# A change to a kernel

A Trainium2 kernel in raw Bass. Each change is traced through the code before it is run; then its result is given, and at the end why.

## The inputs

From the reference program:

~~~python
kernel_name = 'mk_gnn_resnorm_d2_gnn_r64_b82a0f'
~~~

The reference program's inputs, by name, type and shape:

~~~text
x: float32 [100000, 64]
src: int32 [25000]
dst: int32 [25000]
edge_type_50: int32 [25000]
L0_gnn_W1: float32 [64, 64]
L0_gnn_b1: float32 [64]
L0_gnn_W2: float32 [64, 64]
L0_gnn_b2: float32 [64]
L0_gnn_gamma: float32 [64]
L0_gnn_beta: float32 [64]
L0_gnn_eps: float32 [1]
L1_gnn_w0_rel: float32 [50, 4, 16, 16]
L1_gnn_w0_root: float32 [64, 64]
L1_gnn_b0: float32 [64]
L1_gnn_w1_rel: float32 [50, 4, 16, 16]
L1_gnn_w1_root: float32 [64, 64]
L1_gnn_b1: float32 [64]
L1_gnn_w2_rel: float32 [50, 64, 64]
L1_gnn_w2_root: float32 [64, 64]
L1_gnn_b2: float32 [64]
~~~

## The kernel

This version passes the check below. Parts that the changes do not touch are left out, as marked.

~~~python
import numpy as np
import concourse.bass as bass
from concourse import mybir
from contextlib import ExitStack
F32 = mybir.dt.float32
BF16 = mybir.dt.bfloat16
I32 = mybir.dt.int32
F16 = mybir.dt.float16
ALU = mybir.AluOpType
ACT = mybir.ActivationFunctionType
AX = mybir.AxisListType
N, E, D, R = 100000, 25000, 64, 50
L = 3
P = 128
T = 8
TE = -(-E // (P * T)) * T
EP = P * TE
PE_FULL = E // TE
GE = TE // T
TS = -(-(E // P + R) // T) * T
NS = P * TS
GS = TS // T
ROWS = P * T
GD_FULL = N // ROWS
REST = (N - GD_FULL * ROWS) // T
GD = GD_FULL + 1
U = 4
W = T * D
REC = 4
WD = D + REC
BIG = 1 << 23
BINS = 10
DIGIT = 5
RADIX = 1 << DIGIT
PASSES = -(-(N - 1).bit_length() // DIGIT)
HALF = TS // 2
EPS = 1e-5
SHORT = T
HT = T // 2
HW = HT * D
SU = 3
XB = 8
BLOCK = 1024
BLOCKS = -(-N // BLOCK)
RING = 4
def pairs(n):
    return [list(range(i, min(i + 2, n))) for i in range(0, n, 2)]
SLOT_STEPS = pairs(GS)
SUM_STEPS = pairs(GE)
STEPS = len(SLOT_STEPS) + len(SUM_STEPS)
MIXED = L * STEPS
DENSE_ONLY = GD - MIXED
FIRST = dict(dense=MIXED, mix=0)
COUNTED = [("node", g) for g in range(GD)] + [("base", g) for g in range(GE)] + [("sum", g) for g in range(GE)]
ROUNDS = [COUNTED[i:i + SU] for i in range(0, len(COUNTED), SU)]
FREE_ROUNDS = (GD + GE) // SU
EARLY_ROUNDS = 22
LEAD = GE
QUART = TS // 4
HOT_PER_ROUND = 8
HOT_ROUNDS = -(-TE // HOT_PER_ROUND)
assert ROWS == BLOCK and BLOCKS <= P and (GD + GE) % SU == 0
assert EARLY_ROUNDS < HOT_ROUNDS < FREE_ROUNDS <= EARLY_ROUNDS + GE + 4
assert PE_FULL * TE == E and REST * T + GD_FULL * ROWS == N and HALF <= P and DENSE_ONLY > 0
def iters(n, u):
    return -(-n // u)
def width(stage):
    return 2 if stage == "mix" else U
def norm_round(stage, i, us):
    return i * width(stage) + us[0][0] if stage in ("mix", "fin", "edge") else i
def norm_cols(us):
    return slice(us[0][0] * T, us[0][0] * T + T * len(us))
def per_buffer(n, u, k):
    return (n - k + u - 1) // u
class Signals:
    def __init__(self, make, plan):
        self.sem, self.base = {}, {}
        for name, uses in plan.items():
            self.sem[name] = make(name)
            done = 0
            for stage, count in uses:
                self.base[name, stage] = done
                done += count
    def at(self, name, stage, count):
        return self.base[name, stage] + count
def rounds(eng, n, u, body, last=P):
    full, rest = divmod(n, u)
    if not rest and last != P:
        full, rest = full - 1, u
    for i in range(full):
        body(i, [(k, P) for k in range(u)])
    if rest:
        body(full, [(k, P if k < rest - 1 else last) for k in range(rest)])
def build(nc, x, src, dst, etype, W1, b1, W2, b2, gamma, beta, eps, w0_rel, w0_root, b0, w1_rel,
          w1_root, c1, w2_rel, w2_root, c2, out):
    ctx = ExitStack()
    with ctx:
        def sb(name, shape, dt=F32):
            return ctx.enter_context(nc.sbuf_tensor(name, shape, dt))
        def dram(name, shape, dt=F32):
            return nc.dram_tensor(name, shape, dt, kind="Internal").ap()
        def sem(name):
            return ctx.enter_context(nc.semaphore(name))
# ... lines 104 to 117 left out
        before = sb("before", [P, P])
# ... lines 119 to 179 left out
        orow = [sb(f"orow{u}", [P, W]) for u in range(U)]
        ybn = sb("ybn", [P, len(COUNTED) * 6])
        mom = sb("mom", [P, 2, D])
        sums = sb("sums", [P, 12])
        st = sb("st", [P, U * T, 6])
        lns = sb("lns", [P, 6, U * T])
        lnb = sb("lnb", [P, U * T])
        st2 = sb("st2", [P, U * T, 6])
        lns2 = sb("lns2", [P, 6, U * T])
        lnb2 = sb("lnb2", [P, U * T])
# ... lines 190 to 217 left out
        bank = [ctx.enter_context(nc.psum_tensor(f"bank{k}", [P, 512], F32)) for k in range(8)]
# ... lines 219 to 233 left out
        def edge_rows(a, g, n=1):
            return a.rearrange("(p t) d -> p (t d)", p=P)[:, bass.ds(g * W, W)]
        def node_rows(a, g, p):
            if p != P:
                return a[GD_FULL * ROWS:N, :].rearrange("(p j) d -> p (j d)", j=T)
            return a[0:GD_FULL * ROWS, :].rearrange("(g p j) d -> g p (j d)", p=P, j=T)[bass.ds(g, 1)] \
                .rearrange("o p w -> (o p) w")
        def hidden_rows(a, g):
            return a[g * P:(g + 1) * P, :]
        def slot_view(l, g):
            return slot_rows[l].rearrange("(p t) w -> p t w", p=P)[:, g * T:(g + 1) * T, 0:D]
        def slot_tile(b):
            return wide_flat[b][:, 0:W].rearrange("p (t d) -> p t d", d=D)
        def record_view(g):
            return slot_rows[0].rearrange("(p t) w -> p (t w)", p=P)[:, bass.ds(g * T * WD, T * WD)]
# ... lines 249 to 257 left out
        }
        size = dict(edge=2 * GE, dense=DENSE_ONLY, mix=MIXED, fin=GE)
        def in_turn(stages):
            return [s for s in size if s in stages or (s == "mix" and "dense" in stages)]
        def uses(stage, u):
            return per_buffer(size[stage], width(stage), u) if u < width(stage) else 0
        def is_dst(u):
            return 1 - u % 2
        def norms(stage):
            return size[stage] if stage in ("mix", "fin", "edge") else iters(size[stage], U)
# ... lines 268 to 287 left out
        SG = Signals(sem, plan)
        S, at = SG.sem, SG.at
        def free(name, stage, i, u):
            return at(name, stage, U - width(stage) + i * width(stage) + u + 1)
        def nth(name, stage, i, u):
            return at(name, stage, i * width(stage) + u + 1)
        def nth_after_free(name, stage, i, u):
            return at(name, stage, U + i * width(stage) + u + 1)
# ... lines 296 to 328 left out
        base_ready, base_relu = sem("base_ready"), sem("base_relu")
        base_out = [sem(f"base_out{h}") for h in range(2)]
        pre_turned, pre_copied, pre_rows = (sem("pre_" + k) for k in ("turned", "copied", "rows"))
        next_w = sem("next_weights")
        open_got, open_fixed, open_put = sem("open_got"), sem("open_fixed"), sem("open_put")
        got = [sem(f"msgs_got{h}") for h in range(RING)]
        joined, added = sem("rows_joined"), sem("chunk_added")
        dst_in, dst_out = sem("dst_rows_in"), sem("dst_rows_out")
        RADIX_STEPS = 2 + 2 * RADIX // 8 + 3 + 1 + 6 + 5 * RADIX // 8 - 1 + 2
        DV = {}
        WTS = 16 * 31
        NEXT_W = (0, 6, 7)
        def slot_no_of(l, j):
            return l * GS + j
        def chunk_of(l, g):
            return l * GE + g
        def dst_bank(g, k):
            return bank[4 + 2 * (g % 2) + k]
        def nth_use(n, ring):
            return n // ring + 1
        def dense_at(d):
            return d // 2, [(d % 2, P)]
        def stat_no(r, u):
            return r * SU + u
        def stat_rows(kind, g):
            return REST if (kind, g) == ("node", GD - 1) else P
        def hidden_before(n, u):
            return sum(1 for m in range(u, n, SU) if COUNTED[m][0] != "base")
        HID_STORES = [hidden_before(len(COUNTED), u) for u in range(SU)]
        def hot_tiles(r):
            return range(r * HOT_PER_ROUND, min((r + 1) * HOT_PER_ROUND, TE))
        COUNT_ALL = len(COUNTED)
        block = ctx.enter_context(nc.Block())
        @block.vector
        def _(dve):
            steps = [0]
            def step(ins, name=None):
                steps[0] += 1
                ins.then_inc(s_dve, 1)
                dve.wait_ge(s_dve, steps[0])
                if name:
                    DV[name] = steps[0]
            tt, ts, stt, scan = dve.tensor_tensor, dve.tensor_scalar, dve.scalar_tensor_tensor, dve.tensor_tensor_scan
            dve.sem_inc(S["v_ready"], U)
            dve.sem_inc(S["v2_ready"], U)
            dve.sem_inc(S["v_final"], U)
            dve.memset(const[:, 0:1], EPS / 4)
            dve.memset(const[:, 1:2], EPS)
            dve.memset(pick3[:, :], 0.0)
            for k in range(L + 1):
                ins = dve.memset(bias3[k][:, :], 0.0)
            step(ins, "consts")
            for k in range(3):
                ins = dve.memset(pick3[32 * k:32 * k + 1, :], 1.0)
            step(ins)
            hotv = hot.rearrange("p (r t) -> p r t", t=TE)
            cumv = cum.rearrange("p (r t) -> p r t", t=TE)
            def mark(step, keyf, c, nb, n=P):
                step(tt(hotv[0:n, 0:nb], keyf[0:n, :].unsqueeze(1).to_broadcast([n, nb, TE]),
                        bins[0:n, c * nb:(c + 1) * nb].unsqueeze(2).to_broadcast([n, nb, TE]), ALU.is_equal))
            def count(step, keyf, total, nb, n=P):
                for c in range(total // nb):
                    mark(step, keyf, c, nb, n)
                    lo = c * nb * TE
                    step(scan(cum[0:n, lo:lo + nb * TE], ones[0:n, 0:1].to_broadcast([n, nb * TE]), hot[0:n, 0:nb * TE],
                              0.0 if c == 0 else cum[0:n, lo - 1:lo], ALU.mult, ALU.add))
                dve.memset(excl[0:n, 0:1], 0.0)
                step(dve.tensor_copy(endv[0:n, 0:total], cumv[0:n, 0:total, TE - 1]))
                step(dve.tensor_copy(excl[0:n, 1:total], endv[0:n, 0:total - 1]))
                step(tt(tot[0:n, 0:total], endv[0:n, 0:total], excl[0:n, 0:total], ALU.subtract))
            def place(step, keyf, total, nb, n=P):
                for c in range(total // nb):
                    mark(step, keyf, c, nb, n)
                    part = cumv[0:n, c * nb:(c + 1) * nb, :]
                    step(tt(part, part, off[0:n, c * nb:(c + 1) * nb].unsqueeze(2).to_broadcast([n, nb, TE]), ALU.add))
                    step(tt(part, part, hotv[0:n, 0:nb], ALU.mult))
                    step(dve.tensor_reduce((slotf if c == 0 else tmpf)[0:n, :], part.rearrange("p r t -> p t r"), AX.X, ALU.add))
                    if c:
                        step(tt(slotf[0:n, :], slotf[0:n, :], tmpf[0:n, :], ALU.add))
            dve.wait_ge(s_fill, 5)
            dve.wait_ge(s_idx, 16 * 7)
            step(tt(tmpf[:, :], dprev[:, :], dsti[:, :], ALU.is_gt))
            step(dve.tensor_reduce(out_of_order[:, :], tmpf[:, :], AX.X, ALU.max), "order_seen")
            dve.wait_ge(s_pe, 1)
            step(ts(unsorted[:, :], bank[0][0:1, 0:1], 1.0, None, ALU.min), "order_known")
            flag = dve.value_load(unsorted[0:1, 0:1], min_val=0, max_val=1)
            with dve.If(flag > 0):
                n = PE_FULL
                dve.tensor_copy(edge_s[0:n, :, 0], srci[0:n, :])
                dve.tensor_copy(edge_s[0:n, :, 1], dsti[0:n, :])
                dve.tensor_copy(edge_s[0:n, :, 2], reli[0:n, :])
                dve.tensor_copy(edge_s[0:n, :, 3], dsti[0:n, :]).then_inc(s_q["step"], 1)
                dve.wait_ge(s_q["step"], 1)
                with dve.Fori(0, PASSES) as k:
                    done = [0]
                    def link(ins):
                        done[0] += 1
                        ins.then_inc(s_q["step"], 1)
                        dve.wait_ge(s_q["step"], k * RADIX_STEPS + done[0] + 1)
# ... lines 428 to 512 left out
            def agg_group(g):
                return agg[:, g * W:(g + 1) * W]
            def stat_round(r):
                for u, (kind, g) in enumerate(ROUNDS[r]):
                    n = stat_no(r, u)
                    if kind == "node":
# ... lines 519 to 521 left out
                    dve.wait_ge(st_in[b], 16 * nth_use(n, XB))
                    if kind == "sum":
                        stt(rows[:, :], rows[:, :], eps1[:, 0:1], agg_group(g), ALU.mult, ALU.add).then_inc(st_mask, 1)
                        dve.wait_ge(st_mask, g + 1)
                    rv = rows[:, :].rearrange("p (t d) -> p t d", d=D)
                    tt(rv, rv, late, ALU.mult).then_inc(st_x0, 1)
                if r < HOT_ROUNDS:
                    for t in hot_tiles(r):
# ... lines 530 to 532 left out
                        ts(hot_lo[t % 4], iota_lo[:, :], block_lo[:, t:t + 1], None, ALU.is_equal).then_inc(hot_made, 1)
                for u, (kind, g) in enumerate(ROUNDS[r]):
                    n = stat_no(r, u)
                    dve.wait_ge(st_y, n + 1)
# ... lines 537 to 579 left out
            def carry_rows(use, turn):
                dve.wait_ge(S["end_turned"], at("end_turned", use, 1))
                dve.tensor_copy(endT[:, :], bank[turn][0:D, 0:P]).then_inc(S["carry_step"], 1)
                dve.wait_ge(S["carry_step"], at("carry_step", use, 1))
                scan(carT[:, 1:P + 1], akT[:, :], endT[:, :], 0.0, ALU.mult, ALU.add).then_inc(S["carry_step"], 1)
                dve.wait_ge(S["carry_turned"], at("carry_turned", use, 1))
                dve.tensor_copy(carry[:, :], bank[turn + 1][:, 0:D]).then_inc(S["carry_step"], 1)
                dve.wait_ge(S["carry_step"], at("carry_step", use, 3))
# ... lines 588 to 603 left out
            add_carry("neigh", vr[2])
            for r in range(FREE_ROUNDS, len(ROUNDS)):
                stat_round(r)
            dve.wait_ge(st_done, COUNT_ALL)
            for k, (a, b) in enumerate(((0, GD), (GD, GD + GE), (GD + GE, COUNT_ALL))):
                ins = dve.bn_aggr(sums[:, 2 * k:2 * k + 2], ybn[:, a * 6:b * 6])
            for k, n in enumerate((N // 2, -EP // 2, EP // 2)):
                ins = dve.memset(share[:, :, k:k + 1], float(n))
            step(ins)
# ... lines 613 to 639 left out
            def layer_norm(*a):
                norm_stats(*a)
                norm_rows(*a)
# ... lines 643 to 659 left out
            def norm_rows(stage, i, us, buf, stats_, small, nb, names, dest=None):
                seen, inner, var, std, final = names
                q, r = norm_cols(us), norm_round(stage, i, us)
                c = lambda k: at(inner, stage, r * 4 + k)
                dve.wait_ge(S[std], at(std, stage, r + 1))
                dve.reciprocal(small[:, 5, q], small[:, 4, q]).then_inc(S[inner], 1)
                dve.wait_ge(S[inner], c(3))
                stt(nb[:, q], small[:, 0, q], -0.5, small[:, 5, q], ALU.mult, ALU.mult).then_inc(S[inner], 1)
                dve.wait_ge(S[inner], c(4))
                for u, p in us:
                    k = u * T
                    rows = buf[u][0:p, :].rearrange("p (t d) -> p t d", d=D)
                    tt(rows, rows, small[0:p, 5, k:k + T].unsqueeze(2).to_broadcast([p, T, D]), ALU.mult).then_inc(scaled, 1)
                    scales[0] += 1
                    dve.wait_ge(scaled, scales[0])
                    tt(rows if dest is None else dest, rows, nb[0:p, k:k + T].unsqueeze(2).to_broadcast([p, T, D]),
                       ALU.add).then_inc(S[final], 1)
# ... lines 677 to 706 left out
            def dense_x1(stage, i, us):
                sum_x(stage, i, us)
                layer_norm(stage, i, us, vr, st, lns, lnb, LN1)
            def dense_sum(stage, i, us):
                for u, p in us:
                    sm = f"stored{u}" if stage == "dense" else f"out_stored{u}"
                    dve.wait_ge(S["r2_ready"], nth("r2_ready", stage, i, u))
                    dve.wait_ge(S[sm], at(sm, stage, 16 * (i + 1)))
                    dve.wait_ge(S["x1_ready"], nth("x1_ready", stage, i, u))
                    tt(orow[u][0:p, :], bank[2 * u][0:p, :], vr[u][0:p, :], ALU.add).then_inc(S["v2_ready"], 1)
                dve.wait_ge(S["v2_ready"], nth_after_free("v2_ready", stage, i, us[-1][0]))
            def dense_out(stage, i, us):
                dense_sum(stage, i, us)
                layer_norm(stage, i, us, orow, st2, lns2, lnb2, LN2)
            def dense(i, us):
                dense_x1("dense", i, us)
                dense_out("dense", i, us)
# ... lines 724 to 777 left out
            for u in range(2):
                dve.wait_ge(S[f"stored{u}"], at(f"stored{u}", "dense", 16 + 16 * uses("dense", u)))
            def mean(l, j):
                n = slot_no_of(l, j)
                for h in range(2):
                    dve.wait_ge(msg_sums, 2 * n + h + 1)
                    if n >= 2 and not h:
                        dve.wait_ge(msg_out[n % 2], 16 * nth_use(n - 2, 2))
                    tt(ring_d[n % 2][:, h * HW:(h + 1) * HW].rearrange("p (t d) -> p t d", d=D),
                       bank[6 + h][:, :].rearrange("p (t w) -> p t w", w=2 * D)[:, :, 0:D],
                       inv[:, j * T + h * HT:j * T + (h + 1) * HT].unsqueeze(2).to_broadcast([P, HT, D]),
                       ALU.mult).then_inc(msg_ready, 1)
            def sum_chunk(l, g):
                a = chunk_of(l, g)
                b = a % RING
                rows, sums = gath[b], part[a % 2]
                dve.wait_ge(got[b], 16 * T * nth_use(a, RING))
                for t in range(T):
                    row = slice(t * D, (t + 1) * D)
                    n = a * T + t
                    if t or g:
                        prev = sums[:, (t - 1) * D:t * D] if t else part[(a - 1) % 2][:, (T - 1) * D:T * D]
                        dve.wait_ge(joined, n)
                        ins = stt(sums[:, row], prev, keep[:, g * T + t:g * T + t + 1], rows[:, row], ALU.mult, ALU.add)
                    else:
                        ins = dve.tensor_copy(sums[:, row], rows[:, row])
                    ins.then_inc(joined, 1)
                dve.wait_ge(joined, (a + 1) * T)
                dve.wait_ge(pre_rows, a + 1)
                tt(agg[:, g * W:(g + 1) * W], dst_bank(g, 1)[:, :], sums[:, :], ALU.add).then_inc(added, 1)
            def first_sum(d):
                i, us = dense_at(d)
                sum_x("mix", i, us)
                norm_stats("mix", i, us, vr, st, lns, lnb, LN1)
            def first_rows(d):
                i, us = dense_at(d)
                norm_rows("mix", i, us, vr, st, lns, lnb, LN1)
            def second_sum(d):
                if d >= 0:
                    i, us = dense_at(d)
                    dense_sum("mix", i, us)
                    norm_stats("mix", i, us, orow, st2, lns2, lnb2, LN2)
            def second_rows(d):
                if d >= 0:
                    i, us = dense_at(d)
                    norm_rows("mix", i, us, orow, st2, lns2, lnb2, LN2)
            for l in range(L):
                for s, group in enumerate(SLOT_STEPS):
                    d = l * STEPS + s
                    second_rows(d - 2)
                    mean(l, group[0])
                    first_sum(d)
                    if len(group) > 1:
                        mean(l, group[1])
                    first_rows(d)
                    second_sum(d - 1)
                for s, group in enumerate(SUM_STEPS):
                    d = l * STEPS + len(SLOT_STEPS) + s
                    second_rows(d - 2)
                    sum_chunk(l, group[0])
                    if len(group) == 1:
                        carry_rows(f"m{l}", 6)
                        if l < L - 1:
                            dve.wait_ge(open_got, 16 * (l + 1))
                            tt(opened[:, :], opened[:, :], carry[:, :], ALU.add).then_inc(open_fixed, 1)
                    first_sum(d)
                    if len(group) > 1:
                        sum_chunk(l, group[1])
                    first_rows(d)
                    second_sum(d - 1)
                if l < L - 1:
                    dve.wait_ge(dst_out, 16 * GE * (l + 1))
                add_carry(f"m{l}", orow[2])
            second_rows(MIXED - 2)
            second_sum(MIXED - 1)
            second_rows(MIXED - 1)
            def final(i, us):
                for u, p in us:
                    g = i * U + u
                    dve.wait_ge(S[f"scattered{u}"], at(f"scattered{u}", "fin", 16 + 16 * T * i))
                    dve.wait_ge(S[f"x1_loaded{u}"], at(f"x1_loaded{u}", "fin", 16 * (i + 1)))
                    tt(vr[u][:, :], agg[:, g * W:(g + 1) * W], aT[u][:, :], ALU.add).then_inc(S["v_final"], 1)
                    dve.wait_ge(S["v_final"], at("v_final", "fin", U + g + 1))
                    layer_norm("fin", i, [(u, p)], vr, st, lns, lnb, LN1)
            rounds(dve, GE, U, final)
        @block.sync
        def _(sp):
            for k, sm in enumerate([S[f"out_stored{h}"] for h in range(2)]):
                sp.dma_start(primer[:, 24 + k:25 + k], eps.rearrange("(p o) -> p o", p=1)).then_inc(sm, 16)
            sp.wait_ge(s_fill, 1)
            v2 = lambda a, n: a[0:n * TE].rearrange("(p t) -> p t", t=TE)
            sp.dma_start(srci[0:PE_FULL, :], v2(src, PE_FULL)).then_inc(s_idx, 16)
            sp.dma_start(dsti[0:PE_FULL, :], v2(dst, PE_FULL)).then_inc(s_idx, 16)
            sp.dma_start(reli[0:PE_FULL, :], v2(etype, PE_FULL)).then_inc(s_idx, 16)
            sp.dma_start(dprev[1:PE_FULL, :], dst[TE - 1:E - 1].rearrange("(p t) -> p t", t=TE)).then_inc(s_idx, 16)
            sp.dma_start(dprev[0:1, 1:TE], dst[0:TE - 1].rearrange("(p t) -> p t", p=1)).then_inc(s_idx, 16)
            sp.dma_start(dnext[0:PE_FULL - 1, :], dst[1:E - TE + 1].rearrange("(p t) -> p t", t=TE)).then_inc(s_idx, 16)
            sp.dma_start(dnext[PE_FULL - 1:PE_FULL, 0:TE - 1],
                         dst[E - TE + 1:E].rearrange("(p t) -> p t", p=1)).then_inc(s_idx, 16)
            sp.wait_ge(s_dve, DV["order_known"])
            flag = sp.value_load(unsorted[0:1, 0:1], min_val=0, max_val=1)
            with sp.If(flag > 0):
                with sp.Fori(0, PASSES) as k:
                    sp.wait_ge(s_q["scattered"], 16 * TE * (k + 1))
                    sp.dma_start(edge_s[0:PE_FULL, :, :], edge_rec.rearrange("(p t) w -> p t w", t=TE)).then_inc(s_q["loaded"], 16)
# ... lines 883 to 890 left out
            for h in range(2):
# ... lines 892 to 894 left out
                for tile, b in ((b1c, b1), (rootb[0], b0), (rootb[1], c1), (rootb[2], c2)):
                    sp.dma_start(tile[q, :], b.rearrange("(d o) -> d o", o=1)).then_inc(s_wts, 16)
            for k, b in enumerate((b2, gamma, beta, b0, c1, c2)):
                sp.dma_start(row_v[:, k, :], b.partition_broadcast(P)).then_inc(s_wts, 16)
            sp.dma_start(eps1[:, :], eps.partition_broadcast(P)).then_inc(s_wts, 16)
# ... lines 900 to 911 left out
            sp.dma_start(key_line[0:1].rearrange("(p o) -> p o", p=1), zeros[0:1, 0:1]).then_inc(s_zero, 16)
            with sp.Fori(0, GS) as g:
                sp.dma_start(record_view(g), zeros[:, 0:T * WD]).then_inc(s_zero, 16)
            def load_nodes(stage, i, us):
# ... lines 916 to 923 left out
            def store_gathered(n):
                b, g = n % RING, n % GE
                sp.wait_ge(x_got[b], 16 * T * nth_use(n, RING))
                sp.dma_start(edge_rows(dst_x if n < GE else src_x, g), gath[b][:, :]).then_inc(x_put[b], 16)
# ... lines 928 to 933 left out
            def load_edge(g):
                d, s = 2 * g, 2 * g + 1
                u, v = d % U, s % U
                sp.wait_ge(S["v_ready"], free("v_ready", "edge", s // U, v))
                sp.dma_start(xr[v][:, :], edge_rows(src_x, g)).then_inc(S[f"loaded{v}"], 16)
                sp.dma_start(aT[u][:, :], hidden_rows(dst_hid, g)).then_inc(S[f"loaded{u}"], 16)
                sp.dma_start(xr[u][:, :], edge_rows(dst_x, g)).then_inc(S[f"loaded{u}"], 16)
            def store_edge(g):
                u = 2 * g % U
                sp.wait_ge(S["x1_ready"], at("x1_ready", "edge", 2 * g + 1))
                sp.dma_start(edge_rows(dst_rows[0], g), vr[u][:, :]).then_inc(S[f"stored{u}"], 16)
# ... lines 945 to 959 left out
            for h in range(4):
                if h == 3:
                    sp.wait_ge(s_dve, DV["quarter_read"])
                sp.dma_start(rec_in[h], sv[:, h * QUART * WD:(h + 1) * QUART * WD]).then_inc(s_rin[h], 16)
            def shift_keys():
                sp.wait_ge(s_dve, DV["key_turned"])
                kl = key_line[1:NS + 1].rearrange("(h t c) -> t h c", h=2, c=P)
                sp.dma_start(kl, keyT.rearrange("t (h c) -> t h c", h=2)).then_inc(s_key, 16)
                sp.wait_ge(s_key, 16)
                sp.dma_start(keyP.rearrange("t (h c) -> t h c", h=2),
                             key_line[0:NS].rearrange("(h t c) -> t h c", h=2, c=P)).then_inc(s_key, 16)
            def load_slots(l, j):
                n = slot_no_of(l, j)
                if n >= RING:
                    sp.wait_ge(s_turned, n - RING + 1)
                if l:
                    m = slot_no_of(l - 1, j)
                    sp.wait_ge(base_out[m % 2], 16 * nth_use(m, 2))
                sp.dma_start(slot_tile(n % RING), slot_view(l, j)).then_inc(slot_loaded[n % RING], 16)
            def store_messages(l, j):
                n = slot_no_of(l, j)
                sp.wait_ge(msg_ready, 2 * n + 2)
                sp.dma_start(edge_rows(msg_rows, j), ring_d[n % 2][:, :]).then_inc(msg_out[n % 2], 16)
            def load_dense(d):
                if d < MIXED:
                    i, us = dense_at(d)
                    load_nodes("mix", i, us)
            def store_dense(d):
                if d >= 0:
                    i, us = dense_at(d)
                    u = us[0][0]
                    sp.wait_ge(S["out_ready"], nth("out_ready", "mix", i, u))
                    sp.dma_start(node_rows(out, d, P), orow[u][:, :]).then_inc(S[f"out_stored{u}"], 16)
            def store_chunk(l, g):
                if l < L - 1:
                    sp.wait_ge(added, chunk_of(l, g) + 1)
                    sp.dma_start(edge_rows(dst_rows[l + 1], g), agg[:, g * W:(g + 1) * W]).then_inc(dst_out, 16)
            for j in range(RING):
                load_slots(0, j)
            shift_keys()
            for i, us in dense_rounds[1:]:
                load_nodes("dense", i, us)
            sp.wait_ge(S["v_ready"], at("v_ready", "mix", U))
            load_dense(0)
            sp.wait_ge(s_dve, DV["slots_ready"])
            sp.dma_start(agg[:, :], dst_rows[0].rearrange("(p t) d -> p (t d)", p=P)).then_inc(dst_in, 16)
            for l in range(L):
                for s, group in enumerate(SLOT_STEPS):
                    d = l * STEPS + s
                    for j in group:
                        if j + RING < GS:
                            load_slots(l, j + RING)
                        if j == group[0]:
                            load_dense(d + 1)
                            store_dense(d - 3)
                        store_messages(l, j)
                for s, group in enumerate(SUM_STEPS):
                    d = l * STEPS + len(SLOT_STEPS) + s
                    if s == 0:
                        sp.wait_ge(msg_sums, 2 * slot_no_of(l + 1, 0))
                        if l == 0:
                            blocks(w1_rel, w1_root, c1, next_w)
                        elif l == 1:
                            sp.dma_start(wv[0:D, :, 0:D], w2_rel.rearrange("r d o -> d r o")).then_inc(next_w, 16)
                    load_dense(d + 1)
                    store_dense(d - 3)
                    if s == 1 and l < L - 1:
                        for j in range(RING):
                            load_slots(l + 1, j)
                    for g in group:
                        store_chunk(l, g)
            store_dense(MIXED - 3)
            store_dense(MIXED - 2)
            store_dense(MIXED - 1)
            def load_x1(i, us):
                for u, _ in us:
                    if i:
                        sp.wait_ge(S["v_final"], at("v_final", "fin", U + (i - 1) * U + u + 1))
                    sp.dma_start(aT[u][:, :], edge_rows(dst_rows[0], i * U + u)).then_inc(S[f"x1_loaded{u}"], 16)
            rounds(sp, GE, U, load_x1)
        @block.gpsimd
        def _(pool):
            def pad():
                pool.sem_inc(s_pad, 1)
            for w_ in (w1, w2, root[0], root[1], root[2], rel_w):
                pool.memset(w_[:, :], 0.0)
            for t_, v_ in ((srci, 0), (dsti, N), (reli, R), (dprev, -1)):
                pool.memset(t_[:, :], v_)
            pool.memset(dnext[:, :], N).then_inc(s_fill, 1)
            for b in range(RING):
                pool.memset(gath[b][:, :], 0.0)
            pool.memset(opened[:, :], 0.0)
            pool.memset(zeros[:, :], 0.0).then_inc(s_fill, 1)
            for k, sm in enumerate([S[f"scattered{u}"] for u in range(U)]):
                pool.dma_start(primer[:, k:k + 1], eps.rearrange("(p o) -> p o", p=1)).then_inc(sm, 16)
            pool.iota(iota_lo[:, :], [[1, BLOCK]], base=0, channel_multiplier=0, allow_small_or_imprecise_dtypes=True)
            pool.iota(iota_hi[:, :], [[1, P]], base=0, channel_multiplier=0, allow_small_or_imprecise_dtypes=True)
            pool.iota(bins[:, :], [[1, R]], base=0, channel_multiplier=0, allow_small_or_imprecise_dtypes=True)
            pool.iota(tile_no[:, :], [[HALF, 2]], base=0, channel_multiplier=1, allow_small_or_imprecise_dtypes=True)
            pool.iota(slot_no[:, :], [[HALF * P, 2], [1, P]], base=0, channel_multiplier=P,
                      allow_small_or_imprecise_dtypes=True)
            pool.iota(edge1[:, :], [[1, TE]], base=1, channel_multiplier=TE, allow_small_or_imprecise_dtypes=True)
            pool.memset(ident[:, :], 0.0)
            pool.memset(fold[:, :], 0.0)
            pool.memset(before[:, :], 1.0)
# ... lines 1065 to 1106 left out
            def look_up(g):
                for k in range(T):
                    t = g * T + k
                    pool.indirect_dma_start(
                        out=rec[:, t, 1:2], out_offset=None, in_=node_table[:, :],
                        in_offset=bass.IndirectOffsetOnAxis(ap=srci[:, t:t + 1], axis=0)).then_inc(looked, 16)
# ... lines 1113 to 1121 left out
            for g in range(LEAD):
                look_up(g)
            pool.wait_ge(s_zero, 16 * (1 + GS))
            for g in range(GE):
                to_slots(g)
# ... lines 1127 to 1133 left out
            for l in range(L):
                if l:
# ... lines 1136 to 1144 left out
                    pool.wait_ge(open_put, 16 * l)
                for j in range(GS):
                    n = slot_no_of(l, j)
                    b = n % RING
# ... lines 1149 to 1184 left out
        def _(act):
# ... lines 1186 to 1189 left out
            def root_std(stage, var, std, i, us, k):
                act.wait_ge(S[var], at(var, stage, norm_round(stage, i, us) + 1))
                q = norm_cols(us)
                small = lns2 if var == "var2_ready" else lns
                act.activation(small[:, 4, q], small[:, 3, q], ACT.Sqrt, bias=const[:, k:k + 1],
                               scale=1.0 / D).then_inc(S[std], 1)
            def load_counted(n):
# ... lines 1197 to 1203 left out
                act.dma_start(x_in[b][0:p, :], rows).then_inc(st_in[b], 16)
            for r, group in enumerate(ROUNDS):
                for u, (kind, g) in enumerate(group):
                    n, w = stat_no(r, u), 4 * stat_rows(kind, g)
                    act.wait_ge(st_turned, n + 1)
                    act.activation(xT[u][:, 0:w], bank[2 * u][:, 0:w], ACT.Copy).then_inc(st_copied, 1)
                for u, (kind, g) in enumerate(group):
                    n, w = stat_no(r, u), 4 * stat_rows(kind, g)
                    act.wait_ge(st_hid, n + 1)
# ... lines 1213 to 1215 left out
                    act.activation(aT[u][:, 0:w], bank[2 * u + 1][:, 0:w], ACT.Relu, bias=b1c[:, 0:1],
                                   scale=1.0 if kind == "sum" else eps1[:, 0:1]).then_inc(st_relu, 1)
                for u, (kind, g) in enumerate(group):
                    n, w = stat_no(r, u), 4 * stat_rows(kind, g)
                    if kind != "base":
# ... lines 1221 to 1242 left out
            def copy_x1(stage, i, us):
                for u, p in us:
                    act.wait_ge(S["x1_turned"], nth("x1_turned", stage, i, u))
                    act.activation(xT[u][:, 0:4 * p], bank[2 * u + 1][:, 0:4 * p], ACT.Copy).then_inc(S["x1_copied"], 1)
            def root_relus(stage, i, us):
                for u, p in us:
                    act.wait_ge(S["r0_ready"], nth("r0_ready", stage, i, u))
                    act.activation(aT[u][:, 0:4 * p], bank[2 * u][:, 0:4 * p], ACT.Relu, bias=rootb[0][:, 0:1]).then_inc(S["r0_relu"], 1)
                for u, p in us:
                    act.wait_ge(S["r1_ready"], nth("r1_ready", stage, i, u))
                    act.activation(xT[u][:, 0:4 * p], bank[2 * u + 1][:, 0:4 * p], ACT.Relu, bias=rootb[1][:, 0:1]).then_inc(S["r1_relu"], 1)
# ... lines 1254 to 1262 left out
            def copy_slots(l, j):
                n = slot_no_of(l, j)
                f = ACT.Relu if l else ACT.Copy
                act.wait_ge(s_turned, n + 1)
                if n >= 2:
                    act.wait_ge(msg_sums, 2 * (n - 1))
                act.activation(slots_t[n % 2][0][0:D, :], bank[4 + n % 2][0:D, :], f)
                act.activation(slots_t[n % 2][1][0:D, :], bank[4 + n % 2][D:P, :], f).then_inc(s_copied, 1)
            def next_rows(l, j):
                if l == L - 1:
                    return
                n = slot_no_of(l, j)
                b = n % 2
                for h in range(2):
                    act.wait_ge(msg_ready, 2 * n + h + 1)
                    if n >= 2 and not h:
                        act.wait_ge(base_out[b], 16 * nth_use(n - 2, 2))
                    act.activation(ring_s[b][:, h * HW:(h + 1) * HW].rearrange("p (t d) -> p t d", d=D),
                                   bank[6 + h][:, :].rearrange("p (t w) -> p t w", w=2 * D)[:, :, D:2 * D],
                                   ACT.Relu).then_inc(base_relu, 1)
                act.wait_ge(base_relu, 2 * n + 2)
                act.dma_start(slot_view(l + 1, j), ring_s[b][:, :].rearrange("p (t d) -> p t d", d=D)).then_inc(base_out[b], 16)
            def copy_dst(l, g):
                a = chunk_of(l, g)
                act.wait_ge(pre_turned, a + 1)
                if a >= 2:
                    act.wait_ge(pre_rows, a - 1)
                act.activation(dst_t[a % 2][:, :], dst_bank(g, 0)[:, :], ACT.Relu if l else ACT.Copy).then_inc(pre_copied, 1)
            def r0_relu(d):
                if d >= 0:
                    i, us = dense_at(d)
                    u = us[0][0]
                    act.wait_ge(S["r0_ready"], nth("r0_ready", "mix", i, u))
                    act.activation(aT[u][:, :], bank[2 * u][:, :], ACT.Relu, bias=rootb[0][:, 0:1]).then_inc(S["r0_relu"], 1)
            def r1_relu(d):
                if d >= 0:
                    i, us = dense_at(d)
                    u = us[0][0]
                    act.wait_ge(S["r1_ready"], nth("r1_ready", "mix", i, u))
                    act.activation(xT[u][:, :], bank[2 * u + 1][:, :], ACT.Relu, bias=rootb[1][:, 0:1]).then_inc(S["r1_relu"], 1)
            def second_copy(d):
                if d >= 0:
                    copy_x1("mix", *dense_at(d))
            def second_std(d):
                if d >= 0:
                    root_std("mix", "var2_ready", "std2_ready", *dense_at(d), 1)
            for l in range(L):
                for s, group in enumerate(SLOT_STEPS):
                    d = l * STEPS + s
                    copy_slots(l, group[0])
                    second_std(d - 2)
                    second_copy(d - 1)
                    r0_relu(d - 1)
                    next_rows(l, group[0])
                    if len(group) > 1:
                        copy_slots(l, group[1])
                    r1_relu(d - 1)
                    root_std("mix", "var_ready", "std_ready", *dense_at(d), 0)
                    if len(group) > 1:
                        next_rows(l, group[1])
                for s, group in enumerate(SUM_STEPS):
                    d = l * STEPS + len(SLOT_STEPS) + s
                    copy_dst(l, group[0])
                    second_std(d - 2)
                    second_copy(d - 1)
                    r0_relu(d - 1)
                    if len(group) > 1:
                        copy_dst(l, group[1])
                    r1_relu(d - 1)
                    root_std("mix", "var_ready", "std_ready", *dense_at(d), 0)
            second_std(MIXED - 2)
            second_copy(MIXED - 1)
            r0_relu(MIXED - 1)
            r1_relu(MIXED - 1)
            second_std(MIXED - 1)
            def final(i, us):
                for u, p in us:
                    root_std("fin", "var_ready", "std_ready", i, [(u, p)], 1)
            rounds(act, GE, U, final)
        @block.tensor
        def _(pe):
            mm = pe.matmul
            step = [0]
            def done(ins):
                step[0] += 1
                ins.then_inc(s_pe, 1)
            pe.wait_ge(s_fill, 5)
            pe.wait_ge(s_dve, DV["order_seen"])
            done(mm(bank[0][:, 0:1], ones[:, :], out_of_order[:, :], start=True, stop=True))
            pe.wait_ge(s_dve, DV["order_known"])
            flag = pe.value_load(unsorted[0:1, 0:1], min_val=0, max_val=1)
            with pe.If(flag > 0):
                n = PE_FULL
                with pe.Fori(0, PASSES) as k:
                    pe.wait_ge(s_q["counted"], k + 1)
                    pe.sem_inc(s_pad_pe, 1)
                    mm(bank[0][0:n, 0:RADIX], before[0:n, 0:n], tot[0:n, 0:RADIX], start=True, stop=True)
                    mm(bank[0][0:n, RADIX:2 * RADIX], ones[0:n, 0:n], tot[0:n, 0:RADIX], start=True, stop=True).then_inc(s_q["summed"], 1)
            pe.wait_ge(s_dve, DV["counted"])
            mm(bank[0][:, 0:R], before[:, :], tot[:, :], start=True, stop=True)
            done(mm(bank[0][:, R:2 * R], ones[:, :], tot[:, :], start=True, stop=True))
            pe.wait_ge(s_dve, DV["tile_rel"])
            mm(bank[1][0:1, 0:HALF], relt[:, 0:1], ident[0:HALF, 0:HALF], start=True, stop=True)
            done(mm(bank[1][0:1, HALF:TS], relt[:, 1:2], ident[0:HALF, 0:HALF], start=True, stop=True))
            mm(bank[2][0:1, P:P + 1], ones[:, 0:1], openk[:, SHORT:SHORT + 1], start=True, stop=True)
            done(mm(bank[2][0:D, 0:P], ak[:, :], ident[:, :], start=True, stop=True))
            pe.wait_ge(s_dve, DV["sorted"])
            pe.wait_ge(s_wts, WTS)
            def turn(dest, rows, p):
                for j in range(4):
                    ins = pe.transpose(dest[:, j * p:(j + 1) * p], rows[0:p, j * P:(j + 1) * P], ident[0:p, 0:p])
                return ins
            def rows_out(dest, lhs, w, bias, p):
                if bias is not None:
                    mm(dest[0:p, :], pick3[:, 0:p], bias[:, :], start=True, stop=False, skip_group_check=True)
                for j in range(4):
                    ins = mm(dest[0:p, j * P:(j + 1) * P], lhs[:, j * p:(j + 1) * p], w[:, :], start=bias is None,
                             stop=True, skip_group_check=True)
                return ins
            def stat_round(r):
                group = ROUNDS[r]
                for u, (kind, g) in enumerate(group):
                    n, p = stat_no(r, u), stat_rows(kind, g)
                    if kind == "node":
# ... lines 1387 to 1391 left out
                    turn(bank[2 * u], x_in[n % XB], p).then_inc(st_turned, 1)
                for u, (kind, g) in enumerate(group):
                    n, w = stat_no(r, u), 4 * stat_rows(kind, g)
                    pe.wait_ge(st_copied, n + 1)
# ... lines 1396 to 1398 left out
                if r < HOT_ROUNDS:
                    for t in hot_tiles(r):
# ... lines 1401 to 1404 left out
                        ins.then_inc(hot_used, 1)
                for u, (kind, g) in enumerate(group):
                    n, w = stat_no(r, u), 4 * stat_rows(kind, g)
                    pe.wait_ge(st_relu, n + 1)
# ... lines 1409 to 1415 left out
            def carry_turns(use, end, b):
                pe.transpose(bank[b][0:D, 0:P], end, ident[:, :]).then_inc(S["end_turned"], 1)
                pe.wait_ge(S["carry_step"], at("carry_step", use, 2))
                pe.transpose(bank[b + 1][:, 0:D], carT[:, 0:P], ident[0:D, 0:D]).then_inc(S["carry_turned"], 1)
                pe.wait_ge(S["carry_step"], at("carry_step", use, 3))
            pe.wait_ge(s_dve, DV["table_ready"])
            pe.wait_ge(summed, TE)
            carry_turns("neigh", agg[:, (TE - 1) * D:TE * D], 6)
            for r in range(FREE_ROUNDS, len(ROUNDS)):
                stat_round(r)
            pe.wait_ge(s_dve, DV["moments"])
# ... lines 1427 to 1444 left out
            def dense_y(stage, i, us):
                for u, p in us:
                    pe.wait_ge(S[f"loaded{u}"], at(f"loaded{u}", stage, 32 * (i + 1)))
                    pe.wait_ge(S["v2_ready"], free("v2_ready", stage, i, u))
                    rows_out(bank[2 * u], aT[u] if stage == "dense" else hid_mix[u], w2n, bias3[0], p).then_inc(S["y_ready"], 1)
            def turn_x1(stage, i, us):
                for u, p in us:
                    pe.wait_ge(S["x1_ready"], nth("x1_ready", stage, i, u))
                    turn(bank[2 * u + 1], vr[u], p).then_inc(S["x1_turned"], 1)
            def root_0(stage, i, us):
                for u, p in us:
                    pe.wait_ge(S["x1_copied"], nth("x1_copied", stage, i, u))
                    mm(bank[2 * u][:, 0:4 * p], root[0][:, :], xT[u][:, 0:4 * p], start=True, stop=True).then_inc(S["r0_ready"], 1)
            def root_1(stage, i, us):
                for u, p in us:
                    pe.wait_ge(S["r0_relu"], nth("r0_relu", stage, i, u))
                    mm(bank[2 * u + 1][:, 0:4 * p], root[1][:, :], aT[u][:, 0:4 * p], start=True, stop=True).then_inc(S["r1_ready"], 1)
            def root_2(stage, i, us):
                for u, p in us:
                    pe.wait_ge(S["r1_relu"], nth("r1_relu", stage, i, u))
                    rows_out(bank[2 * u], xT[u], root[2], bias3[3], p).then_inc(S["r2_ready"], 1)
            def dense(i, us):
                dense_y("dense", i, us)
                turn_x1("dense", i, us)
                root_0("dense", i, us)
                root_1("dense", i, us)
                root_2("dense", i, us)
# ... lines 1472 to 1500 left out
            def turn_slots(l, j):
                n = slot_no_of(l, j)
                b = n % RING
                pe.wait_ge(fetched[b], 16 * T * nth_use(n, RING))
                if n >= 2:
                    pe.wait_ge(s_copied, n - 1)
                if l and j < 2:
                    pe.wait_ge(added, chunk_of(l, 0))
                for k in range(0, T, 2):
                    ins = pe.transpose(bank[4 + n % 2][:, k * D:(k + 2) * D], wide_flat[b][:, k * D:(k + 2) * D], ident[:, :])
                ins.then_inc(s_turned, 1)
            def weight_columns(j):
                return [pe.value_load(rel_tab[0:1, j * T + k:j * T + k + 1]) for k in range(T)]
            def slot_products(l, j, w_at):
                n = slot_no_of(l, j)
                pe.wait_ge(s_copied, n + 1)
                for h in range(2):
                    if n:
                        pe.wait_ge(msg_ready, 2 * n - 1 + h)
                        if l < L - 1 or j == 0:
                            pe.wait_ge(base_relu, 2 * n - 1 + h)
                    for k in range(h * HT, (h + 1) * HT):
                        ins = mm(bank[6 + h][:, (k % HT) * 2 * D:(k % HT + 1) * 2 * D],
                                 slots_t[n % 2][k % 2][0:D + 1, (k // 2) * P:(k // 2 + 1) * P],
                                 rel_w[0:D + 1, bass.ds(w_at[k], 2 * D)], start=True, stop=True)
                    ins.then_inc(msg_sums, 1)
            def turn_dst(l, g):
                a = chunk_of(l, g)
                if l == 0:
                    pe.wait_ge(dst_in, 16)
                else:
                    pe.wait_ge(S["carried"], at("carried", f"m{l - 1}", D))
                if g < 2:
                    pe.wait_ge(s_copied, slot_no_of(l + 1, 0))
                    pe.wait_ge(msg_ready, 2 * slot_no_of(l + 1, 0))
                    pe.wait_ge(base_relu, 2 * slot_no_of(min(l + 1, L - 1), 0))
                else:
                    pe.wait_ge(pre_copied, a - 1)
                turn(dst_bank(g, 0), agg[:, g * W:(g + 1) * W], P).then_inc(pre_turned, 1)
            def dst_root(l, g):
                a = chunk_of(l, g)
                pe.wait_ge(pre_copied, a + 1)
                if g >= 2:
                    pe.wait_ge(added, a - 1)
                rows_out(dst_bank(g, 1), dst_t[a % 2], root[l], bias3[1 + l], P).then_inc(pre_rows, 1)
            def second_turn(d):
                if d >= 0:
                    turn_x1("mix", *dense_at(d))
            def second_root(root_k, d):
                if d >= 0:
                    root_k("mix", *dense_at(d))
            for l in range(L):
                if l:
                    pe.wait_ge(next_w, 16 * NEXT_W[l])
                for s, group in enumerate(SLOT_STEPS):
                    d = l * STEPS + s
                    w_at = weight_columns(group[0])
                    turn_slots(l, group[0])
                    second_turn(d - 1)
                    slot_products(l, group[0], w_at)
                    dense_y("mix", *dense_at(d))
                    second_root(root_0, d - 1)
                    if len(group) > 1:
                        w_at = weight_columns(group[1])
                        turn_slots(l, group[1])
                    second_root(root_1, d - 1)
                    if len(group) > 1:
                        slot_products(l, group[1], w_at)
                    second_root(root_2, d - 1)
                for s, group in enumerate(SUM_STEPS):
                    d = l * STEPS + len(SLOT_STEPS) + s
                    turn_dst(l, group[0])
                    second_turn(d - 1)
                    dst_root(l, group[0])
                    dense_y("mix", *dense_at(d))
                    second_root(root_0, d - 1)
                    if len(group) > 1:
                        turn_dst(l, group[1])
                    second_root(root_1, d - 1)
                    if len(group) > 1:
                        dst_root(l, group[1])
                    second_root(root_2, d - 1)
                pe.wait_ge(joined, chunk_of(l + 1, 0) * T)
                carry_turns(f"m{l}", part[(chunk_of(l, GE) - 1) % 2][:, (T - 1) * D:T * D], 6)
            second_turn(MIXED - 1)
            second_root(root_0, MIXED - 1)
            second_root(root_1, MIXED - 1)
            second_root(root_2, MIXED - 1)
_INS = ['x', 'src', 'dst', 'edge_type_50', 'L0_gnn_W1', 'L0_gnn_b1', 'L0_gnn_W2', 'L0_gnn_b2', 'L0_gnn_gamma',
        'L0_gnn_beta', 'L0_gnn_eps', 'L1_gnn_w0_rel', 'L1_gnn_w0_root', 'L1_gnn_b0', 'L1_gnn_w1_rel',
        'L1_gnn_w1_root', 'L1_gnn_b1', 'L1_gnn_w2_rel', 'L1_gnn_w2_root', 'L1_gnn_b2']
def kernel(**inputs):
    import concourse.bacc as _bacc
    from concourse.bass_utils import run_bass_kernel_spmd as _run
    nc = _bacc.Bacc("TRN2", target_bir_lowering=False, num_devices=1)
    arrays, args = {}, []
    for name in _INS:
        a = np.ascontiguousarray(inputs[name])
        arrays[f"in_{name}_dram"] = a
        args.append(nc.dram_tensor(f"in_{name}_dram", a.shape, mybir.dt.from_np(a.dtype), kind="ExternalInput").ap())
    out = nc.dram_tensor("out_0_dram", (N, D), F32, kind="ExternalOutput").ap()
    build(nc, *args, out)
    r = _run(nc, [arrays], core_ids=[0])
    return r.results[0]["out_0_dram"]
~~~

## The check

Each version is built for the chip and then run in the instruction-level simulator with its race detector on. The run must end, and the outputs must be finite and agree with the reference within bounds. A version can fail by a data race, a semaphore race, a deadlock, NaN or inf, wrong values, a read of memory that it has not written, or a refusal by the build. The simulator fills memory that was never written with NaN and refuses most reads of bytes that still belong to an earlier tile.

## Change 1, to the kernel above

~~~diff
--- before.py
+++ after.py
@@ -45,10 +45,11 @@
 RING = 4
 def pairs(n):
     return [list(range(i, min(i + 2, n))) for i in range(0, n, 2)]
-SLOT_STEPS = pairs(GS)
+SINGLES = 14
+SLOT_STEPS = [[[j] for j in range(SINGLES)] + [[j + SINGLES for j in p] for p in pairs(GS - SINGLES)]] + [pairs(GS)] * (L - 1)
 SUM_STEPS = pairs(GE)
-STEPS = len(SLOT_STEPS) + len(SUM_STEPS)
-MIXED = L * STEPS
+STEP_0 = [sum(len(SLOT_STEPS[m]) + len(SUM_STEPS) for m in range(l)) for l in range(L + 1)]
+MIXED = STEP_0[L]
 DENSE_ONLY = GD - MIXED
 FIRST = dict(dense=MIXED, mix=0)
 COUNTED = [("node", g) for g in range(GD)] + [("base", g) for g in range(GE)] + [("sum", g) for g in range(GE)]
@@ -373,6 +374,7 @@
             dve.sem_inc(S["v2_ready"], U)
             dve.sem_inc(S["v_final"], U)
             dve.memset(const[:, 0:1], EPS / 4)
+            dve.memset(st2[:, :, :], 0.0)
             dve.memset(const[:, 1:2], EPS)
             dve.memset(pick3[:, :], 0.0)
             for k in range(L + 1):
@@ -822,8 +824,8 @@
                     i, us = dense_at(d)
                     norm_rows("mix", i, us, orow, st2, lns2, lnb2, LN2)
             for l in range(L):
-                for s, group in enumerate(SLOT_STEPS):
-                    d = l * STEPS + s
+                for s, group in enumerate(SLOT_STEPS[l]):
+                    d = STEP_0[l] + s
                     second_rows(d - 2)
                     mean(l, group[0])
                     first_sum(d)
@@ -832,7 +834,7 @@
                     first_rows(d)
                     second_sum(d - 1)
                 for s, group in enumerate(SUM_STEPS):
-                    d = l * STEPS + len(SLOT_STEPS) + s
+                    d = STEP_0[l] + len(SLOT_STEPS[l]) + s
                     second_rows(d - 2)
                     sum_chunk(l, group[0])
                     if len(group) == 1:
@@ -1004,8 +1006,8 @@
             sp.wait_ge(s_dve, DV["slots_ready"])
             sp.dma_start(agg[:, :], dst_rows[0].rearrange("(p t) d -> p (t d)", p=P)).then_inc(dst_in, 16)
             for l in range(L):
-                for s, group in enumerate(SLOT_STEPS):
-                    d = l * STEPS + s
+                for s, group in enumerate(SLOT_STEPS[l]):
+                    d = STEP_0[l] + s
                     for j in group:
                         if j + RING < GS:
                             load_slots(l, j + RING)
@@ -1014,7 +1016,7 @@
                             store_dense(d - 3)
                         store_messages(l, j)
                 for s, group in enumerate(SUM_STEPS):
-                    d = l * STEPS + len(SLOT_STEPS) + s
+                    d = STEP_0[l] + len(SLOT_STEPS[l]) + s
                     if s == 0:
                         sp.wait_ge(msg_sums, 2 * slot_no_of(l + 1, 0))
                         if l == 0:
@@ -1307,8 +1309,8 @@
                 if d >= 0:
                     root_std("mix", "var2_ready", "std2_ready", *dense_at(d), 1)
             for l in range(L):
-                for s, group in enumerate(SLOT_STEPS):
-                    d = l * STEPS + s
+                for s, group in enumerate(SLOT_STEPS[l]):
+                    d = STEP_0[l] + s
                     copy_slots(l, group[0])
                     second_std(d - 2)
                     second_copy(d - 1)
@@ -1321,7 +1323,7 @@
                     if len(group) > 1:
                         next_rows(l, group[1])
                 for s, group in enumerate(SUM_STEPS):
-                    d = l * STEPS + len(SLOT_STEPS) + s
+                    d = STEP_0[l] + len(SLOT_STEPS[l]) + s
                     copy_dst(l, group[0])
                     second_std(d - 2)
                     second_copy(d - 1)
@@ -1552,8 +1554,8 @@
             for l in range(L):
                 if l:
                     pe.wait_ge(next_w, 16 * NEXT_W[l])
-                for s, group in enumerate(SLOT_STEPS):
-                    d = l * STEPS + s
+                for s, group in enumerate(SLOT_STEPS[l]):
+                    d = STEP_0[l] + s
                     w_at = weight_columns(group[0])
                     turn_slots(l, group[0])
                     second_turn(d - 1)
@@ -1568,7 +1570,7 @@
                         slot_products(l, group[1], w_at)
                     second_root(root_2, d - 1)
                 for s, group in enumerate(SUM_STEPS):
-                    d = l * STEPS + len(SLOT_STEPS) + s
+                    d = STEP_0[l] + len(SLOT_STEPS[l]) + s
                     turn_dst(l, group[0])
                     second_turn(d - 1)
                     dst_root(l, group[0])
~~~

### Trace

1. The hunks in order.
 - Constants: `SLOT_STEPS` becomes a list per layer, `STEP_0` replaces `STEPS`, and `MIXED` and `DENSE_ONLY` change.
 - DVE prologue: a new `memset` of `st2` to 0.0.
 - DVE, SP, ACT and PE mix loops: the slot steps iterate `SLOT_STEPS[l]`, and `d` comes from `STEP_0[l]` in both loops. Touched through `d`, among others: buffers `xr`, `vr`, `orow`, `aT`, `xT`, `hid_mix` [0..1], banks 0-3, and the stage semaphores. Touched through `j`, among others: banks 4-7, `wide_flat`, `ring_d`, `ring_s`, `slots_t`.

2. Numbers. TE=200, GE=25, TS=248, GS=31, GD=98, REST=84. Before the change there were 16+13=29 steps per layer, so MIXED=87 and DENSE_ONLY=11. Now `pairs(17)` has 9 groups shifted by 14, ending in [30], so layer 0 has 14+9=23 slot steps covering j=0..30 once each. STEP_0=[0,36,65,94], MIXED=94 and DENSE_ONLY=4. `DENSE_ONLY > 0` holds. All four engines take `d` from the same two expressions, so d runs over 0..93 without a gap.

3. Does the dense stage still fit `rounds`? With n=4, u=4 and last=84, `if not rest and last != P` gives full=0, rest=4, so there is one body with (0,128),(1,128),(2,128),(3,84). Before it was 4+4+3, with the short tile on u=2 in the third round. `dense_rounds[1:]` is now empty, which is a legal loop. How the omitted `dense` lines consume the first round is not visible.

4. Is anything on u=3, partitions 84..127, read unwritten? `norm_rows` works on `small[:, 5, q]` over all 128 partitions, with q=0:32, from statistics in `st2`. With a single dense round and u=3 short, nothing else writes `st2[84:128, 24:32, :]` before this use. The added `dve.memset(st2[:, :, :], 0.0)` supplies it. It precedes `step(ins, "consts")` in the same strict-FIFO Vector queue, long before any dense instruction. Zero statistics give variance 0, then `Sqrt` with a positive bias, then a finite reciprocal. Row operations use `[0:p]`, so the padding never reaches `out`. FP32 memset into SBUF is legal.

5. Does `st` need the same? It serves LN1. The edge stage precedes dense in `size` and has 50 norms (`norms("edge")` returns size 50), one per unit. Units 3, 7, ... use columns 24:32 through `norm_cols`, on 128-row edge tiles. The body of `norm_stats` and the edge loop are left out, but a norm count of 50 over both parities leaves columns 24:32 written.

6. Semaphore bases at dense to mix. Write B for the dense base of `v_ready`. Dense unit idx leaves the count at B+4+idx+1. The mix base is B+4. `free` for mix i=0, u=0 gives B+4+2+1=B+7, which is idx 2, later than idx 0 on that buffer. For u=1 it gives B+8, idx 3. For i=1, u=0 it gives B+9, mix unit 0. The SP wait `at("v_ready", "mix", U)` is B+8, all four dense units. `v2_ready` has the same form. In the last trip, d=93 has i=46, u=1 and waits for unit 91, the previous use of buffer 1.

7. `stored{u}`: `uses("dense", u)` is (4-u+3)//4=1 for each u. The DVE waits `16 + 16 * uses` for u=0 and 1 before mix writes `orow[0]` and `orow[1]`. `orow[2]` feeds `add_carry`, which is left out; its last dense use was in the final dense round before and still is.

8. PSUM at the transition. Dense u=3 owns banks 6 and 7, and is now in the final round, which it was not before. Can `slot_products(0, 0)` write bank 6 while `dense_sum` still reads it? For n=0 the only wait is `s_copied` >= 1. That increment comes from ACT `copy_slots(0, 0)`. Ahead of it in the ACT queue stands the dense stage's Sqrt, since `norm_rows` needs std2 from `root_std`, and that waits on `var2_ready`. The DVE reaches the statistics only after `dve.wait_ge(S["v2_ready"], nth_after_free(... us[-1][0]))`, that is, after the bank 6 read of u=3. Thus the chain v2_ready, var2_ready, ACT order, s_copied orders it. Bank 7's ACT reader, the r1 relu, precedes the copy in the same FIFO and PE also waits `r1_relu` in `root_2`.

9. Bank 4 in `turn_slots(0, 0)`: its last reader in the dense stage is `dense_sum` u=2. This was in the last round before (idx 10) and is now idx 2. The guard, if one stands ahead of the loop, is in left-out PE lines; it cannot be read. Bank 5's last reader is the u=2 r1 relu, which `root_2` waits for.

10. Repeated singles: can they deadlock? Take a middle trip, d=7, n=7.
 - PE: `turn_slots` needs s_copied 6, from earlier steps. `second_turn(6)` needs x1_ready(6), from DVE step 6 `first_rows`, which needs ACT step 6's final `root_std`. That ACT step's `r1_relu(5)` needs PE step 6's `root_1`. All are earlier.
 - `slot_products(7)` needs s_copied 8 (ACT step 7's first item, which waits only s_turned 8 and msg_sums 12), msg_ready 13 and 14, and base_relu 13 and 14, from mean and next_rows of n=6.
 - `dense_y(7)` needs the `v2_ready` of unit 5, made by `second_sum(5)` at DVE step 6, after PE step 6's `root_2`.
 - `root_0(6)` needs ACT `second_copy(6)`, behind `second_std(5)`, whose variance is from DVE step 6.
 - DVE `second_sum(6)` needs the store of unit 4, issued by SP step 7 `store_dense(4)` after `second_rows(4)` in DVE step 6. SP first runs `load_slots(0, 11)`, needing s_turned 8, already made by PE step 7. No cycle.

11. First and boundary trips. At d=0 every d-1 and d-2 helper is guarded by `d >= 0`. SP at j=0 loads slot 4 after s_turned 1, then dense 1. At d=14 the group is [14,15]: its first half is the same as above and its second half follows the previous pair pattern, with n=15 waiting on n=14. The step with [30] is d=22, followed by sum step d=23. In layer 1, d=36 starts on u=0, where the old start 29 was on u=1. Dense parity touches banks 0-3 only, while slot and sum work stays on banks 4-7, so parity creates no bank meeting.

12. Buffers free of each other for singles: `ring_d[n % 2]` rewrites wait `msg_out` for n-2, `ring_s` waits `base_out` for n-2, and `slots_t` waits `msg_sums` 2(n-1). All are by n, independent of grouping. `mean(n+1)` overwriting is not a PSUM matter; PE overwrites banks 6 and 7 only after msg_ready and base_relu.

13. Node coverage and the tail. Mix writes nodes 0..93 with `node_rows(out, d, P)`, all full tiles since GD_FULL=97. Dense starts at `FIRST["dense"]`=94 and covers 94..97, with 97 short. The closing `store_dense(91..93)` completes the stores. `load_dense(94)` is refused by `d < MIXED`. The last reads of `aT[0]` and `aT[1]` precede `out_ready`, which SP has waited for before `load_x1`.

14. Weighing. No printed line yields a fault. The riskiest new access is the matmul write into bank 6 right after the short u=3 tile; the `us[-1][0]` wait in `dense_sum`, carried by `var2_ready` and the ACT queue, closes it. The new full-height read of `st2` is closed by the memset. Residual risk lies in omitted lines that may alias u=3 buffers or assume several dense rounds. The forecast is that the version passes.

Verdict before the run: it passes the check (chance of passing: 81 in 100).

### Result

The version passed the check. It also gave the right result on a Trainium2 chip.

## Why change 1 passed

A near version read memory that it had not written, or went out of bounds:

~~~text
RuntimeError: Attempt to read data for sbuf tensor st2 (id: 99) accessed memory that's partially uninitialized
~~~

From that version to this one:

~~~diff
--- before.py
+++ after.py
@@ -375,4 +375,5 @@
             dve.sem_inc(S["v_final"], U)
             dve.memset(const[:, 0:1], EPS / 4)
+            dve.memset(st2[:, :, :], 0.0)
             dve.memset(const[:, 1:2], EPS)
             dve.memset(pick3[:, :], 0.0)
~~~

The constants hunk raises `MIXED` to 94, so `DENSE_ONLY` falls from 11 to 4. `rounds` then makes one dense body: u=0..2 with 128 rows, u=3 with 84. Before, the split was 4+4+3, so full rounds had filled columns 24:32 of `st2` on every partition, and the short tile sat at u=2 in the third round, over rows already written. With a single round nothing has written `st2[84:128, 24:32, :]`.

The near version stops with "sbuf tensor st2 (id: 99) accessed memory that's partially uninitialized". It lacks only `dve.memset(st2[:, :, :], 0.0)`. The reading line is in `norm_stats`, which is left out. Likely it reads all partitions of `st2`, as `norm_rows` reads `small[:, 5, q]` at full height. The memset stands at the head of the Vector program, before `step(ins, "consts")`, where the engine waits on its own semaphore, so it has finished before the dense stage.

`st` needs no memset by the printed size: the edge stage has 50 units and comes first. The rule comes from the check and the message: every byte that a Vector instruction reads must have been written, used or not. The row operations take `[0:p]`, so the padding would likely not reach `out` on a chip; not run.

The trace in hindsight. The forecast was right. Steps 3 and 4 decided it: they found the single dense round, the short u=3 tile and the unwritten `st2[84:128, 24:32, :]`, and the near version's message names that tensor. Step 14 ranked the bank 6 write as the riskiest access; the near run shows that the `st2` read was the place that breaks. Steps 4 and 5 rested on the left-out `norm_stats`, step 6 on the left-out signal plan, and step 9 on left-out PE lines. The pass settles for the simulator the bank 4 doubt of step 9, the stage bases of step 6 and the deadlock question of step 10; the chip run gave the right result.

To carry over. When a change cuts the rounds of a stage whose last tile is short, check which rows and columns of each full-height statistics buffer earlier full rounds had been filling. With only one round left, something else must write them before the first read, or the reads must leave them out.
